# A change to a kernel

A Trainium2 kernel in raw Bass. Each change is traced through the code before it is run; then its result is given, and at the end why.

## The inputs

From the reference program:

~~~python
kernel_name = 'mk_conv_seq_d4_conv_nchw512_r4_7381de'
~~~

The reference program's inputs, by name, type and shape:

~~~text
x: float32 [16, 128, 16, 16]
L0_conv_w1: float32 [16, 256]
L0_conv_b1: float32 [16]
L0_conv_w2: float32 [128, 16]
L0_conv_b2: float32 [128]
L1_conv_reduce_w: float32 [64, 128]
L1_conv_reduce_b: float32 [64]
L1_conv_dw_w: float32 [64, 1, 3, 3]
L1_conv_dw_b: float32 [64]
L1_conv_bn_gamma: float32 [64]
L1_conv_bn_beta: float32 [64]
L1_conv_bn_mean: float32 [64]
L1_conv_bn_var: float32 [64]
L1_conv_gate_w1: float32 [8, 64]
L1_conv_gate_b1: float32 [8]
L1_conv_gate_w2: float32 [64, 8]
L1_conv_gate_b2: float32 [64]
L1_conv_temperature: float32 [8, 1, 1]
L1_conv_post_w: float32 [128, 128]
L1_conv_post_b: float32 [128]
L2_conv_gamma: float32 [128]
L2_conv_beta: float32 [128]
L2_conv_w_qkv: float32 [384, 128]
L2_conv_b_qkv: float32 [384]
L2_conv_w_proj: float32 [128, 128]
L2_conv_b_proj: float32 [128]
L3_conv_Wq: float32 [128, 128, 3, 3]
L3_conv_Wk: float32 [128, 128, 3, 3]
L3_conv_Wv: float32 [128, 128, 3, 3]
L3_conv_Wc: float32 [128, 128, 3, 3]
L3_conv_gamma: float32 [128]
L3_conv_beta: float32 [128]
~~~

## The kernel

This version passes the check below. Parts that the changes do not touch are left out, as marked.

~~~python
from contextlib import ExitStack
import numpy as np
import concourse.bass as bass
from concourse import mybir
N, C, H, W = 16, 128, 16, 16
HW = H * W
PAIRS = N // 2
PX = 2 * HW
P = 128
CH = HW // P
HID0 = 2 * C // 16
MID = C // 2
HID1 = MID // 8
HEADS = 8
DH = C // HEADS
SLOT = 32
QUADS = HEADS * SLOT // P
TAPS = 9
PW = W + 2
MIXES = 4
KH = 3
KC = KH * C
WC = MIXES * KC
POS = (2, 0, 1, 3)
HT = W // 2
GC = C // 32
GPX = P // N
BATCH = 4
BATCHES = HW // GPX // BATCH
L2_SCALE = DH ** -0.5
L3_SCALE = float(1.0 / np.sqrt(np.float32(C)))
FAR = -1e30
EARLY = ("xt", "sum_x", "energy", "e_min", "att0", "att0_inv", "att0t", "o0", "diff0", "hid0", "z0", "se", "x1", "red",
         "taps0", "taps1", "taps2")
PE_SLOTS = {"xt": 2, "hid1": 3, "z1": 4, "energy": 4, "xht": 5, "dft": 7, "att0t": 7, "o0": 9, "dot1": 9, "even": 11,
            "hid0": 13, "filt": 12, "z0": 14, "patt": 14, "y1": 15, "gsum": 17, "red": 19}
ACT_SLOTS = {"xr": 0, "xt": 2, "sum_x": 3, "hid1": 3, "z1": 4, "att0": 6, "att0t": 7, "ab": 7, "o0": 11, "even": 11, "att1": 11,
             "hid0": 13, "filt": 13, "z0": 14, "red": 19}
DVE_SLOTS = {"n2m": 1, "xh": 3, "xht": 5, "e_min": 5, "gate": 6, "att0_inv": 7, "logit1": 9, "att1_n": 12, "post_att": 14,
             "se": 16, "x2": 16, "x1": 17, "gvar": 17, "xn": 19, "taps0": 20, "taps1": 21, "taps2": 22}
POOL_SLOTS = {"rn": 1, "squares": 8, "diff0": 12, "grstd": 18}
SLOTS = 3 * HEADS
UNITS = 6
GROUPS = 6
CONV_NOW = (0, 0, 0, 0, 0, 0, 0, 0, 0, 0, 0, 0, 0, 2, 1, 3, 0, 3, 1, 2, 0, 3, 1, 2)
CONV_NEXT = (3, 3, 0, 3, 0, 3, 1, 3, 2, 0, 0, 0, 0, 0, 0, 0, 0, 0, 0, 0, 0, 0, 0, 0)
CONV_LAST = CONV_NOW
def conv_events(now, rest):
    both = now + rest
    done = [next((s for s in range(len(both)) if sum(both[:s + 1]) >= UNITS * (g + 1)), None) for g in range(GROUPS)]
    last = len(both) - 1
    copied = {done[2 * w]: w for w in range(3) if done[2 * w] is not None}
    summed = {min(done[2 * w] + 1, last): w for w in range(3) if done[2 * w] is not None}
    joined = {min(done[2 * w + 1] + 1, last): w for w in range(3) if done[2 * w + 1] is not None}
    return copied, summed, joined
EVENTS, EVENTS_LAST = conv_events(CONV_NOW, CONV_NEXT), conv_events(CONV_LAST, ())
BUSY_AHEAD, BUSY_EVEN, BUSY_PAIR_1 = 14, 5, {s: 3 for s in range(13)}
BUSY_PAIR_0 = {1: 6, 2: 6, 3: 6, 4: 6, **{s: 3 for s in range(5, 16)}, 16: 6, 17: 6, 18: 6, 19: 6}
BUSY_EARLY = {"xt": 5, "energy": 9, "att0t": 3, "o0": 8, "hid0": 2, "z0": 13, "red": 30}
BUSY_BOTH = {"hid1": 6, "energy": 2, "xht": 4, "att0t": 3, "dot1": 3, "even": 4, "hid0": 1, "patt": 3, "y1": 12, "gsum": 3, "red": 12}
BUSY_NORM = 34
MIX_SLOTS, SPLIT_SLOTS, WLOW_SLOTS = (None, 4, 13), (1, 9, 16), (2, 10, 19)
MIX3_SLOT, SPLIT3_SLOT, WLOW3_SLOT = 2, 6, 7
K_LOW_SLOTS, V_SLOT, HEADS_SLOT, PROJECT_SLOT, ONES_SLOT = (3, 4), 3, 4, 5, 5
WINDOW_SLOTS, ADD_SLOT, RESIDUAL_SLOT, HIGH_SLOTS, LOW_SLOTS = (8, 9), 6, 7, (10, 11), (11, 12)
LN_GROUPS = (slice(0, 2), slice(2, N))
UNITS_V = (2, 2, 2, 2, 2, 2)
UNITS_END = (2, 3, 3, 3, 7)
LAG = 1
OUT_SLOT = 2 * HEADS + 2
F32 = mybir.dt.float32
F32R = mybir.dt.float32r
ALU = mybir.AluOpType
ACT = mybir.ActivationFunctionType
X = mybir.AxisListType.X
XY = mybir.AxisListType.XY
SMALL = [("ident", P), ("lo_rows", 1), ("hi_rows", 1), ("one_row", 1), ("sign_b", 1),
# ... lines 78 to 90 left out
SMALL_W = _o
FIRST_W = AT["gw1"][0]
def program(nc, x, small, convs, out):
    with ExitStack() as ctx:
        def sb(name, shape, dt=F32):
            return ctx.enter_context(nc.sbuf_tensor(name, shape, dt))
        def sem(name):
            return ctx.enter_context(nc.semaphore(name))
        cst = sb("cst", [P, SMALL_W])
        def c(name, rows=P, r0=0):
            a, b = AT[name]
            return cst[r0:r0 + rows, a:b]
# ... lines 103 to 115 left out
        e_min = sb("e_min", [P, 2])
        att0_sum = sb("att0_sum", [P, 2])
        att0_inv = sb("att0_inv", [P, 2])
# ... lines 119 to 132 left out
        n2m = sb("n2m", [P, 1])
# ... lines 134 to 136 left out
        xh = xh_ab[:, 0:HW]
# ... lines 138 to 150 left out
        logit1 = sb("logit1", [P, P])
# ... lines 152 to 155 left out
        att1_n = sb("att1_n", [P, P])
# ... lines 157 to 160 left out
        post_att = sb("post_att", [P, C])
        x2 = sb("x2", [P, 2, HW])
        stats = sb("stats", [P, 2, 6])
        msq = sb("msq", [P, 2, 2])
        gmv = sb("gmv", [P, 2, 2])
# ... lines 166 to 188 left out
        windows = sb("windows", [P, 2, MIXES, H, HT])
        win_0 = sb("win_0", [P, 2, MIXES, 2, H + 2, HT], F32R)
        win_1 = sb("win_1", [P, 2, MIXES, 2, H + 2, HT], F32R)
        win_hi = [w[:, 0, :, :, :, :] for w in (win_0, win_1)]
        win_lo = [w[:, 1, :, :, :, :] for w in (win_0, win_1)]
# ... lines 194 to 223 left out
        bank = [ctx.enter_context(nc.psum_tensor(f"bank{n}", [P, 512], F32)) for n in range(8)]
        FRONT = (0, 1)
        S_BANK = 2
        ST_BANK = (3, 4)
        O_BANK = 5
        S2_BANK = 6
        CONV = 7
        def h_bank(m):
            return (S2_BANK, S_BANK)[m]
        def s_bank(n):
            if n % 2 == 0:
                return S2_BANK
            return O_BANK if n < HEADS else S_BANK
        def s_before(n):
            return max([k + 1 for k in range(n) if s_bank(k) == s_bank(n)], default=0)
# ... lines 239 to 257 left out
        gn_chain, gsum_done, gvar_done, grstd_done, xn_done = sem("gn_chain"), sem("gsum_done"), sem("gvar_done"), sem("grstd_done"), sem("xn_done")
        qk_done, v_done, qk_high, qk_low, v_copied = sem("qk_done"), sem("v_done"), sem("qk_high"), sem("qk_low"), sem("v_copied")
# ... lines 260 to 263 left out
        ht_done, ht_copied, proj_done, x3_done = sem("ht_done"), sem("ht_copied"), sem("proj_done"), sem("x3_done")
        x3_kept = sem("x3_kept")
        win_done, win_high, win_low = sem("win_done"), sem("win_high"), sem("win_low")
        group_done, first_copied, first_summed = sem("group_done"), sem("first_copied"), sem("first_summed")
        join_chain, joined = sem("join_chain"), sem("joined")
# ... lines 269 to 276 left out
        def tiled(t):
            return t[:, :].rearrange("p (t n x) -> p n t x", n=N, x=GPX)
        def batch(b):
            return slice(b * BATCH * P, (b + 1) * BATCH * P)
        def conv_bank(j, g):
            if isinstance(j, int) and j == PAIRS - 1 and g % 2:
                return ST_BANK[0]
            if isinstance(j, int) and j == PAIRS - 2 and g in (3, 5):
                return S2_BANK
            return CONV
        def win_slot(j):
            return 1 if isinstance(j, int) and j == PAIRS - 1 else 0
        def parts(table, s, early, late):
            return [(what, early if what in EARLY else late) for what, at in table.items()
                    if at == s and (early if what in EARLY else late) is not None]
        def conv_steps(kind, j, cj, s):
            if cj is None:
                return []
            if isinstance(j, int) and j == PAIRS - 1:
                now = EVENTS_LAST[kind]
            else:
                now = EVENTS[kind]
            steps = [(cj - 1, EVENTS[kind][s + SLOTS])] if s + SLOTS in EVENTS[kind] and not (isinstance(cj, int) and cj == 0) else []
            return steps + ([(cj, now[s])] if s in now else [])
        def make_windows(dve, src, dst):
            even, odd = src[:, :, :, 0:W:2], src[:, :, :, 1:W:2]
            dve.tensor_scalar(dst[:, 0, :, :, 0:1], odd[:, :, :, 0:1], -1.0, None, ALU.mult)
            dve.tensor_tensor(dst[:, 0, :, :, 1:HT], odd[:, :, :, 0:HT - 1], odd[:, :, :, 1:HT], ALU.subtract)
            half = dve.tensor_tensor(dst[:, 1, :, :, :], even, odd, ALU.add)
            dve.tensor_tensor(dst[:, 2, :, :, :], odd, even, ALU.subtract)
            dve.tensor_copy(dst[:, 3, :, :, HT - 1:HT], even[:, :, :, HT - 1:HT])
            return half, dve.tensor_tensor(dst[:, 3, :, :, 0:HT - 1], even[:, :, :, 0:HT - 1], even[:, :, :, 1:HT],
                                           ALU.subtract)
        def halves(t):
            return t[:, :, :].rearrange("p m (e k) -> p m e k", e=2)
        def after(eng, s, value):
            if not (isinstance(value, int) and value <= 0):
                eng.wait_ge(s, value)
# ... lines 315 to 322 left out
            def load_weights(k):
                if k:
                    sp.wait_ge(w_split, k)
                sp.dma_start(w_stage[:, :], convs[:, k * 3 * KC:(k + 1) * 3 * KC]).then_inc(wst_loaded, 16)
            def load_x(i):
                sp.wait_ge(xt_done, i)
                sp.wait_ge(o0_done, i)
                sp.wait_ge(sum_x_done, i)
                sp.wait_ge(diff0_done, i)
                sp.dma_start(x_in[:, :, :], x_d[:, bass.ds(2 * i, 2), :]).then_inc(x_loaded, 16)
            def store_x3(j):
                sp.wait_ge(x3_done, 2 * j + 2)
                sp.dma_start(out_d[:, bass.ds(2 * j, 2), :], x3_pair[:, :, :]).then_inc(x3_kept, 16)
# ... lines 336 to 355 left out
        def _(pool):
# ... lines 357 to 364 left out
            def mix_weights(k):
                g = [w_stage[:, x * KC:(x + 1) * KC] for x in range(3)]
                u1, u2 = w_mix[:, 0:KC], w_mix[:, KC:2 * KC]
                pool.wait_ge(wst_loaded, 16 * (k + 1))
                pool.tensor_tensor(u1, g[0], g[2], ALU.add).then_inc(w_mixed, 1)
                pool.wait_ge(w_mixed, 3 * k + 1)
                pool.tensor_tensor(u2, u1, g[1], ALU.subtract).then_inc(w_mixed, 1)
                pool.wait_ge(w_mixed, 3 * k + 2)
                pool.tensor_tensor(u1, u1, g[1], ALU.add).then_inc(w_mixed, 1)
            def weights_low(k, hi, lo):
                pool.wait_ge(w_split_hi, 2 * k + 2)
                pool.tensor_tensor(lo[:, 0:2 * KC], w_mix, hi[:, 0:2 * KC].bitcast(F32), ALU.subtract)
                for x in range(2):
                    o = (2 + x) * KC
                    ins = pool.tensor_tensor(lo[:, o:o + KC], w_stage[:, 2 * x * KC:(2 * x + 1) * KC],
                                             hi[:, o:o + KC].bitcast(F32), ALU.subtract)
                ins.then_inc(w_split, 1)
            def stage(what, i):
                if what == "diff0":
                    pool.wait_ge(o0_scaled, 2 * i + 2)
                    pool.wait_ge(x_loaded, 16 * i + 16)
                    pool.tensor_tensor(diff0[:, :, :], x_in[:, :, :], o0[:, :, :], ALU.subtract).then_inc(diff0_done, 1)
                if what == "rn":
                    pool.wait_ge(n2m_done, i + 1)
                    pool.tensor_tensor(rn[:, :], n2m[:, :], pow_half[:, 0:1], ALU.pow).then_inc(rn_done, 1)
                if what == "squares":
                    pool.wait_ge(ab_copied, i + 1)
# ... lines 392 to 395 left out
                if what == "grstd":
                    pool.wait_ge(gvar_done, i + 1)
                    pool.tensor_tensor(grstd[:, :], gvar[:, :], pow_half[:, 0:2], ALU.pow).then_inc(grstd_done, 1)
            def residual(i):
                pool.wait_ge(x2_done, 2 * i + 2)
                after(pool, x3_done, 2 * i)
                pool.tensor_tensor(x2_res[:, :, :].rearrange("p m x -> p (m x)"),
                                   x2[:, :, :].rearrange("p m x -> p (m x)"),
                                   proj_bias[:, :].to_broadcast([P, PX]), ALU.add).then_inc(x2_res_done, 1)
            def window_low(j, m):
                k = win_slot(j)
                pool.wait_ge(win_high, 2 * j + m + 1)
                pool.tensor_tensor(win_lo[k][:, :, m, 1:H + 1, :], windows[:, m, :, :, :],
                                   win_hi[k][:, :, m, 1:H + 1, :].bitcast(F32), ALU.subtract).then_inc(win_low, 1)
            def first_sum(j, w):
                pool.wait_ge(first_copied, 3 * j + w + 1)
                pool.tensor_tensor(first[:, 0, :], first[:, 0, :], first[:, 1, :], ALU.add).then_inc(first_summed, 1)
            def slots(j, late=None, early=None, cj=None):
                for s in range(SLOTS):
                    if s == RESIDUAL_SLOT:
                        residual(j)
                    if s == LOW_SLOTS[1] and not (isinstance(j, int) and j == 0):
                        window_low(j - 1, 1)
                    if cj is None and s in WLOW_SLOTS:
                        k = WLOW_SLOTS.index(s)
                        weights_low(k, w_hi[:, k, :], w_lo[:, k, :])
                    if cj is None and s in MIX_SLOTS:
                        mix_weights(MIX_SLOTS.index(s))
                    if isinstance(cj, int) and cj == 0 and s == MIX3_SLOT:
                        mix_weights(3)
                    if isinstance(cj, int) and cj == 0 and s == WLOW3_SLOT:
                        weights_low(3, w3_hi, w3_lo)
# ... lines 428 to 464 left out
            def low_half(i, s, h):
                pool.wait_ge(last_high, 4 * i + 2 * s + h + 1)
                for m in range(2):
                    ins = pool.tensor_tensor(win_lo[s][:, 2 * h:2 * h + 2, m, 1:H + 1, :],
                                             windows3[s][:, 2 * h:2 * h + 2, m, :, :],
                                             win_hi[s][:, 2 * h:2 * h + 2, m, 1:H + 1, :].bitcast(F32), ALU.subtract)
                ins.then_inc(last_low, 1)
# ... lines 472 to 480 left out
            def split_weights(k, hi):
                act.wait_ge(w_mixed, 3 * k + 3)
                act.activation(w_mix, w_mix, ACT.Copy, scale=0.5).then_inc(w_halved, 1)
                act.activation(hi[:, 2 * KC:].rearrange("p (x c) -> p x c", x=2),
                               w_stage[:, :].rearrange("p (x c) -> p x c", x=3)[:, 0:3:2, :],
                               ACT.Copy).then_inc(w_split_hi, 1)
                act.wait_ge(w_halved, k + 1)
                act.activation(hi[:, 0:2 * KC], w_mix, ACT.Copy).then_inc(w_split_hi, 1)
            def values(i):
                act.wait_ge(v_done, i + 1)
                act.activation(v_t[:, :, :, :, :].rearrange("p m k h w -> p (m k h) w")[:, :, 0:DH],
                               bank[S_BANK][:, :].rearrange("p (n d) -> p n d", d=DH), ACT.Copy).then_inc(v_copied, 1)
            def ones_rows(i):
                for q in range(QUADS):
                    act.wait_ge(qk_low, 4 * i + QUADS + q + 1)
                    act.activation(k_lo[:, q, :], k_lo[:, q, :].bitcast(F32), ACT.Identity, scale=c("hi_rows"),
                                   bias=c("one_row")).then_inc(k_rows, 1)
            def window_high(j, m):
                k = win_slot(j)
                if k == 0:
                    after(act, group_done, GROUPS * j)
                act.wait_ge(win_done, 2 * j + m + 1)
                act.activation(win_hi[k][:, :, m, 1:H + 1, :], windows[:, m, :, :, :], ACT.Copy).then_inc(win_high, 1)
            def first_copy(j, w):
                act.wait_ge(group_done, GROUPS * j + 2 * w + 1)
                if w or win_slot(j):
                    act.wait_ge(joined, 3 * j + w)
                act.activation(first[:, :, :].rearrange("p a x -> p (a x)"), bank[conv_bank(j, 2 * w)][:, :],
                               ACT.Copy).then_inc(first_copied, 1)
# ... lines 510 to 574 left out
            def o2_copy(j, g):
                act.wait_ge(pv_done, 2 * QUADS * j + g + 1)
                after(act, ot_done, 2 * j + g // QUADS)
                act.activation(o2[:, g % QUADS, :], bank[O_BANK][:, g % QUADS * HW:(g % QUADS + 1) * HW],
                               ACT.Copy).then_inc(o2_copied, 1)
            def h_copy(j, m):
                act.wait_ge(ht_done, 2 * j + m + 1)
                act.activation(h_c[:, m, :], bank[h_bank(m)][:, 0:HW], ACT.Copy).then_inc(ht_copied, 1)
            def qk_high_parts(i, what):
                for q in range(QUADS):
                    if what == "q":
                        act.wait_ge(qk_done, 4 * i + q + 1)
                        act.activation(q_hm[:, q, :], bank[FRONT[q]][:, :], ACT.Identity, bias=bq_lo[:, q:q + 1],
                                       scale=c("lo_rows")).then_inc(qk_high, 1)
                    else:
                        act.wait_ge(qk_done, 4 * i + QUADS + q + 1)
                        act.activation(k_hi[:, q, :], bank[ST_BANK[q]][:, :], ACT.Identity,
                                       bias=c("bk")[:, q:q + 1]).then_inc(qk_high, 1)
# ... lines 593 to 655 left out
            def v3t_copy(b):
                act.wait_ge(v3t_done, b + 1)
                if b >= 2:
                    act.wait_ge(virt_done, b - 1)
                act.activation(v3_t[:, b % 2, :, :], bank[2 + b % 2][:, :], ACT.Copy).then_inc(v3t_copied, 1)
# ... lines 661 to 708 left out
        def _(dve):
# ... lines 710 to 724 left out
            def stage(what, i):
# ... lines 726 to 744 left out
                if what in ("taps0", "taps1", "taps2"):
                    dve.wait_ge(red_copied, i + 1)
                    row = int(what[-1])
                    for t in range(3 * row, 3 * row + 3):
# ... lines 749 to 752 left out
                        else:
                            dve.wait_ge(dw_tap, TAPS * i + t)
                            dve.scalar_tensor_tensor(dwa, tap, wt, dwa, ALU.mult,
                                                     ALU.add).then_inc(dw_tap, 1)
                if what == "n2m":
                    dve.wait_ge(n2_done, i + 1)
                    dve.tensor_scalar(n2m[:, :], n2[:, :], 1e-24, None, ALU.max).then_inc(n2m_done, 1)
                if what == "xh":
                    dve.wait_ge(rn_done, i + 1)
                    dve.tensor_scalar(xh, xr[:, :], rn[:, :], None, ALU.mult).then_inc(xh_done, 1)
                    dve.wait_ge(n2m_done, i + 1)
                    dve.tensor_tensor(nrm[:, :], n2m[:, :], rn[:, :], ALU.mult).then_inc(xh_done, 1)
                if what == "xht":
                    dve.wait_ge(xht_done, i + 1)
                    dve.tensor_copy(xh_t[:, :, :].rearrange("p k c -> p (k c)"), bank[1][:, 0:HW]).then_inc(xht_copied, 1)
                if what == "gate":
                    dve.wait_ge(z1_exp, i + 1)
                    dve.tensor_scalar(z1p[:, :], z1[:, :], 1.0, None, ALU.add).then_inc(z1_chain, 1)
                    dve.wait_ge(z1_chain, 3 * i + 1)
                    dve.reciprocal(gate1[:, :], z1p[:, :]).then_inc(z1_chain, 1)
                    dve.wait_ge(z1_chain, 3 * i + 2)
                    dve.tensor_tensor(fscale[:, :], gate1[:, :], n2m[:, :], ALU.mult).then_inc(z1_chain, 1)
                if what == "logit1":
                    if isinstance(i, int) and i == 0:
                        dve.wait_ge(cst2_loaded, 16)
                    dve.wait_ge(dot1_done, i + 1)
                    dve.scalar_tensor_tensor(logit1[:, :], bank[1][:, HW:HW + P], c("temp"), c("mask1"), ALU.mult,
                                             ALU.add).then_inc(logit1_done, 1)
                    dve.wait_ge(logit1_done, i + 1)
                    dve.tensor_reduce(nmax1[:, :], logit1[:, :], X, ALU.max, negate=True).then_inc(nmax1_done, 1)
                if what == "att1_n":
                    dve.wait_ge(att1_exp, i + 1)
                    dve.reciprocal(att1_inv[:, :], att1_sum[:, :]).then_inc(att1_chain, 1)
                    dve.wait_ge(att1_chain, 2 * i + 1)
                    dve.tensor_scalar(att1_n[:, :], att1[:, :], att1_inv[:, :], None, ALU.mult).then_inc(att1_chain, 1)
                if what == "post_att":
                    dve.wait_ge(patt_done, i + 1)
                    dve.wait_ge(xh_done, 2 * i + 2)
                    dve.tensor_scalar(post_att[:, :], bank[1][:, 0:C], nrm[:, :], None, ALU.mult).then_inc(patt_copied, 1)
                if what == "x2":
                    dve.wait_ge(y1_done, i + 1)
                    dve.wait_ge(x1_done, 2 * i + 2)
                    after(dve, x2_res_done, i)
                    for m in range(2):
                        dve.scalar_tensor_tensor(x2[:, m, :], bank[1 - m][:, 0:HW], c("post_b"), x1[:, m, :],
                                                 ALU.add, ALU.add).then_inc(x2_done, 1)
                    for m in range(2):
                        dve.wait_ge(x2_done, 2 * i + m + 1)
                        dve.bn_stats(stats[:, m, :], x2[:, m, :]).then_inc(gn_chain, 1)
                    dve.wait_ge(gn_chain, 7 * i + 2)
                    dve.tensor_tensor(msq[:, :, :], halves(stats)[:, :, :, 1], halves(stats)[:, :, :, 1],
                                      ALU.mult).then_inc(gn_chain, 1)
                    dve.wait_ge(gn_chain, 7 * i + 3)
                    dve.scalar_tensor_tensor(halves(stats)[:, :, :, 2], halves(stats)[:, :, :, 2], 2.0 / HW,
                                             msq[:, :, :], ALU.mult, ALU.add).then_inc(gn_chain, 1)
                if what == "gvar":
                    dve.wait_ge(gsum_done, i + 1)
                    dve.tensor_copy(gmv[:, :, :].rearrange("p m k -> p (m k)"), bank[1][:, 0:4]).then_inc(gn_chain, 1)
                    dve.wait_ge(gn_chain, 7 * i + 5)
                    dve.tensor_tensor(gm2[:, :], gmv[:, :, 0], gmv[:, :, 0], ALU.mult).then_inc(gn_chain, 1)
                    dve.wait_ge(gn_chain, 7 * i + 6)
                    dve.tensor_tensor(gm2[:, :], gmv[:, :, 1], gm2[:, :], ALU.subtract).then_inc(gn_chain, 1)
                    dve.wait_ge(gn_chain, 7 * i + 7)
                    dve.tensor_scalar(gvar[:, :], gm2[:, :], 1e-5, None, ALU.add).then_inc(gvar_done, 1)
                if what == "xn":
                    dve.wait_ge(grstd_done, i + 1)
                    dve.tensor_scalar(ga[:, :], grstd[:, :], c("gn_gamma"), None, ALU.mult).then_inc(xn_done, 1)
                    dve.wait_ge(xn_done, 5 * i + 1)
                    dve.tensor_tensor(gma[:, :], gmv[:, :, 0], ga[:, :], ALU.mult).then_inc(xn_done, 1)
                    dve.wait_ge(xn_done, 5 * i + 2)
                    dve.tensor_scalar(gb[:, :], gma[:, :], -1.0, c("gn_beta"), ALU.mult, ALU.add).then_inc(xn_done, 1)
                    dve.wait_ge(xn_done, 5 * i + 3)
                    for m in range(2):
                        dve.tensor_scalar(xn[:, m, :], x2[:, m, :], ga[:, m:m + 1], gb[:, m:m + 1], ALU.mult,
                                          ALU.add).then_inc(xn_done, 1)
            def qk_low_parts(i, what, quads=range(QUADS)):
                for q in quads:
                    if what == "q":
                        dve.wait_ge(qk_high, 4 * i + q + 1)
                        dve.scalar_tensor_tensor(q_hl[:, q, :], bank[FRONT[q]][:, :], c("bq")[:, q:q + 1],
                                                 q_hm[:, q, :].bitcast(F32), ALU.add, ALU.subtract).then_inc(qk_low, 1)
                    else:
                        dve.wait_ge(qk_high, 4 * i + QUADS + q + 1)
                        dve.scalar_tensor_tensor(k_lo[:, q, :], bank[ST_BANK[q]][:, :], c("bk")[:, q:q + 1],
                                                 k_hi[:, q, :].bitcast(F32), ALU.add, ALU.subtract).then_inc(qk_low, 1)
            def join_max(j, m):
                dve.wait_ge(maxt_done, 2 * j + m + 1)
                if m:
                    dve.wait_ge(st_done, 2 * HEADS * j + HEADS)
                dve.scalar_tensor_tensor(q_max[:, :, :], q_hl[:, :, m * HW:(m + 1) * HW].bitcast(F32), c("hi_rows"),
                                         bank[ST_BANK[1]][:, :].rearrange("p (q x) -> p q x", q=QUADS),
                                         ALU.mult, ALU.add).then_inc(maxt_copied, 1)
            def row_max(j, n):
                m, h = n // HEADS, n % HEADS
                dve.wait_ge(s_done, 2 * HEADS * j + n + 1)
                col = SLOT * (h % 4) + DH
                dve.tensor_reduce(nmax2[:, m, :, h // 4, col:col + 1],
                                  bank[s_bank(n)][:, :].rearrange("p (k s) -> p k s", k=CH), X, ALU.max,
                                  negate=True).then_inc(s_max, 1)
            def normalise(j, m):
                out_h = bank[S_BANK][:, :].rearrange("p (n w) -> p n w", w=SLOT)
                dve.wait_ge(ot_done, 2 * j + m + 1)
                dve.reciprocal(den2[:, :, :].rearrange("p k h -> p (k h)"), out_h[:, :, DH]).then_inc(den_done, 1)
                dve.wait_ge(den_done, 2 * j + m + 1)
                dve.tensor_tensor(h_t[:, :, :].rearrange("p k (h d) -> p (k h) d", d=DH), out_h[:, :, 0:DH],
                                  den2[:, :, :].rearrange("p k h -> p (k h)").unsqueeze(2)
                                  .to_broadcast([P, CH * HEADS, DH]), ALU.mult).then_inc(h_scaled, 1)
            def add_x2(j, m):
                dve.wait_ge(proj_done, 2 * j + m + 1)
                dve.wait_ge(x2_res_done, j + 1)
                after(dve, x3_kept, 16 * j)
                dve.tensor_tensor(x3_pair[:, m, :], bank[h_bank(m)][:, HW:2 * HW], x2_res[:, m, :],
                                  ALU.add).then_inc(x3_done, 1)
            def make_window(j, m):
                dve.wait_ge(x3_done, 2 * j + m + 1)
                after(dve, win_low, 2 * j)
                make_windows(dve, x3_pair[:, m:m + 1, :].rearrange("p m (h w) -> p m h w", w=W),
                             windows[:, m, :, :, :].unsqueeze(2))[1].then_inc(win_done, 1)
            def window_low(j, m):
                k = win_slot(j)
                dve.wait_ge(win_high, 2 * j + m + 1)
                dve.tensor_tensor(win_lo[k][:, :, m, 1:H + 1, :], windows[:, m, :, :, :],
                                  win_hi[k][:, :, m, 1:H + 1, :].bitcast(F32), ALU.subtract).then_inc(win_low, 1)
            def join(j, w):
                second = bank[conv_bank(j, 2 * w + 1)]
                out = tiled(qkv3[w])[:, bass.ds(2 * j, 2), :, :].rearrange("p n (h e) t -> p n h e t", e=2)
                dve.wait_ge(first_summed, 3 * j + w + 1)
                dve.wait_ge(group_done, GROUPS * j + 2 * w + 2)
                dve.tensor_tensor(first[:, 1, :], first[:, 1, :], second[:, 0:HW], ALU.subtract).then_inc(join_chain, 1)
                for e in range(2):
                    if e:
                        dve.wait_ge(join_chain, 3 * j + w + 1)
                    ins = dve.tensor_tensor(out[:, :, :, e, :], first[:, e, :].rearrange("p (n h t) -> p n h t", n=2, t=HT),
                                            second[:, e * HW:(e + 1) * HW].rearrange("p (n h t) -> p n h t", n=2, t=HT),
                                            (ALU.add, ALU.subtract)[e])
                ins.then_inc(joined, 1)
            def slots(j, late=None, early=None, cj=None):
                before = not (isinstance(j, int) and j == 0)
                for s in range(SLOTS):
                    for k, w in conv_steps(2, j, cj, s):
                        join(k, w)
                    if s in (HEADS, 2 * HEADS):
                        join_max(j, s // HEADS - 1)
                    if s < 2 * HEADS:
                        row_max(j, s)
                    if s in K_LOW_SLOTS:
                        qk_low_parts(j, "k", (K_LOW_SLOTS.index(s),))
                    if s in WINDOW_SLOTS and before:
                        make_window(j - 1, WINDOW_SLOTS.index(s))
                    if s == ADD_SLOT and before:
                        add_x2(j - 1, 1)
                    if s == LOW_SLOTS[0] and before:
                        window_low(j - 1, 0)
                    if s == OUT_SLOT:
                        normalise(j, 0)
                    if s == OUT_SLOT + 2:
                        add_x2(j, 0)
                    if s == OUT_SLOT + 3 and late is None:
                        make_window(j, 0)
                        window_low(j, 0)
                    for what, i in parts(DVE_SLOTS, s, early, late):
                        stage(what, i)
# ... lines 915 to 940 left out
            for b in range(BATCHES + 1):
                if b < BATCHES:
# ... lines 943 to 946 left out
                    dve.scalar_tensor_tensor(logits, bank[b % 2][:, :].rearrange("p (g x) -> p g x", g=BATCH),
                                             L3_SCALE, mask, ALU.mult, ALU.add).then_inc(logit3_done, 1)
                    dve.wait_ge(logit3_done, b + 1)
                    dve.tensor_reduce(nmax3[:, b % 2, :], logits, X, ALU.max, negate=True).then_inc(nmax3_done, 1)
                a = b - 1
                if a >= 0:
# ... lines 953 to 958 left out
            for b in range(BATCHES):
                if b >= 2:
                    dve.wait_ge(tot3_done, b - 1)
                for k, (source, ready) in enumerate(((virt[:, batch(b)], virt_copied), (sq3[b % 2], sq3_done))):
                    dve.wait_ge(ready, b + 1)
                    dve.tensor_reduce(sum3[:, b % 2, k, :], source.rearrange("p (g n x) -> p n g x", n=N, x=GPX), XY,
                                      ALU.add).then_inc(sum3_done, 1)
            dve.wait_ge(tot3_done, BATCHES)
            dve.tensor_copy(tmv3[:, :, :].rearrange("p k n -> p (k n)"), bank[0][:, 0:2 * N]).then_inc(ln_chain, 1)
# ... lines 968 to 971 left out
            def factors(g):
                cols = LN_GROUPS[g]
                dve.wait_ge(rstd3_done, g + 1)
                dve.tensor_scalar(la[:, cols], rstd3[:, cols], c("ln_gamma"), None, ALU.mult).then_inc(ln_chain, 1)
                dve.wait_ge(ln_chain, 2 * g + 3)
                dve.tensor_tensor(lma[:, cols], tmv3[:, 0, cols], la[:, cols], ALU.mult).then_inc(ln_chain, 1)
                dve.wait_ge(ln_chain, 2 * g + 4)
                dve.tensor_scalar(lb[:, cols], lma[:, cols], -1.0, c("ln_beta"), ALU.mult, ALU.add).then_inc(ln_ready, 1)
            def last_windows(i, s):
                dve.wait_ge(act3_done, 4 * i + 2 * s + 2)
                after(dve, last_low, 4 * i + 2 * s - 2)
                for half in make_windows(dve, act3[s], windows3[s]):
                    half.then_inc(last_win, 1)
            def first_low(h):
                dve.wait_ge(last_high, h + 1)
                for m in range(2):
                    ins = dve.tensor_tensor(win_lo[0][:, 2 * h:2 * h + 2, m, 1:H + 1, :],
                                            windows3[0][:, 2 * h:2 * h + 2, m, :, :],
                                            win_hi[0][:, 2 * h:2 * h + 2, m, 1:H + 1, :].bitcast(F32), ALU.subtract)
                ins.then_inc(last_low, 1)
# ... lines 992 to 1024 left out
        def _(pe):
            mm, tr = pe.matmul, pe.transpose
            ident = c("ident")
            def product(w, slot, dst, g, k):
                hi, lo = (w_hi[:, w, :], w_lo[:, w, :]) if w < 3 else (w3_hi, w3_lo)
                mix, row = 2 * (g % 2) + k // KH, k % KH
                o = POS[mix] * KC + row * C
                hi, lo = hi[:, o:o + C], lo[:, o:o + C]
                x_hi, x_lo = [t[slot][:, mix, :, row:row + H, :] for t in (win_hi, win_lo)]
                dst = dst[:, k // KH * HW:(k // KH + 1) * HW]
                mm(dst, hi, x_hi, start=(row == 0), stop=False)
                mm(dst, hi, x_lo, start=False, stop=False)
                return mm(dst, lo, x_hi, start=False, stop=(row == KH - 1))
            def keep_busy(n, unused=O_BANK):
                for _ in range(n):
                    mm(bank[unused][:, 0:HW], ones_r[:, :], ones_r[:, :].unsqueeze(1).to_broadcast([P, 2, P]),
                       start=True, stop=True)
            def stage(what, i):
# ... lines 1043 to 1105 left out
                if what == "dot1":
                    pe.wait_ge(ab_copied, i + 1)
                    pe.wait_ge(b_signed_done, i + 1)
                    mm(bank[1][:, HW:HW + P], ab[:, 0, :], ab[:, 0, :], start=True, stop=False)
                    mm(bank[1][:, HW:HW + P], ab[:, 1, :], b_signed[:, :], start=False, stop=True).then_inc(dot1_done, 1)
                if what == "even":
                    pe.wait_ge(logit1_done, i + 1)
                    mm(bank[1][:, 0:HW], ab[:, 0, :], c("even_a"), start=True, stop=False)
                    mm(bank[1][:, 0:HW], ab[:, 1, :], c("even_b"), start=False, stop=True).then_inc(even_done, 1)
                if what == "filt":
                    pe.wait_ge(squares_done, 2 * i + 2)
                    pe.wait_ge(even_copied, i + 1)
                    mm(bank[1][:, HW:2 * HW], ab_sq[:, 0, :], c("inv_aa"), start=True, stop=False)
                    mm(bank[1][:, HW:2 * HW], ab_sq[:, 1, :], c("inv_bb"), start=False, stop=False)
                    mm(bank[1][:, HW:2 * HW], a_times_b[:, :], c("inv_ab"), start=False, stop=True).then_inc(filt_done, 1)
                if what == "patt":
                    pe.wait_ge(att1_chain, 2 * i + 2)
                    pe.wait_ge(filt_scaled, i + 1)
                    mm(bank[1][:, 0:C], att1_n[:, :], c("post1"), start=True, stop=True).then_inc(patt_done, 1)
                if what == "y1":
                    pe.wait_ge(patt_copied, i + 1)
                    pe.wait_ge(z0_exp, i + 1 if isinstance(i, int) and i == PAIRS - 1 else i + 2)
                    for m in range(2):
                        r0 = m * MID
                        mm(bank[1 - m][:, 0:HW], post_att[r0:r0 + MID, :], even[r0:r0 + MID, :], start=True, stop=False)
                        ins = mm(bank[1 - m][:, 0:HW], c("post2", MID, r0), filt[r0:r0 + MID, :], start=False, stop=True)
                    ins.then_inc(y1_done, 1)
                if what == "gsum":
                    pe.wait_ge(gn_chain, 7 * i + 4)
                    mm(bank[1][:, 0:4], c("group"), halves(stats)[:, :, 0, 1:3], start=True, stop=False)
                    mm(bank[1][:, 0:4], c("group"), halves(stats)[:, :, 1, 1:3], start=False, stop=True).then_inc(gsum_done, 1)
            def project(i, what, quads=range(QUADS), early=None):
                xn_all = xn[:, :, :].rearrange("p m x -> p (m x)")
                if what == "q":
                    pe.wait_ge(xn_done, 5 * i + 5)
                    if early is not None:
                        pe.wait_ge(z0_exp, early + 1)
                        pe.wait_ge(red_copied, early + 1)
                if what in "qk":
                    for q in quads:
                        if what == "k":
                            after(pe, st_exp, 2 * HEADS * i - QUADS + 1 + q)
                        dst = bank[(FRONT if what == "q" else ST_BANK)[q]][:, :]
                        mm(dst, c("w" + what)[:, q * P:(q + 1) * P], xn_all, start=True, stop=True).then_inc(qk_done, 1)
                if what == "v":
                    after(pe, h_scaled, 2 * i)
                    for m in range(2):
                        for k in range(CH):
                            o = (m * CH + k) * C
                            ins = mm(bank[S_BANK][:, o:o + C], xn[:, m, k * P:(k + 1) * P], c("wv"), start=True, stop=True)
                    ins.then_inc(v_done, 1)
            def scores(j, n):
                if n in (0, 4):
                    pe.wait_ge(qk_low, 4 * j + n // 4 + 1)
                    pe.wait_ge(qk_high, 4 * j + QUADS + n // 4 + 1)
                if s_before(n):
                    pe.wait_ge(s_max, 2 * HEADS * j + s_before(n))
                elif s_bank(n) == S_BANK:
                    pe.wait_ge(v_copied, j + 1)
                    after(pe, x3_done, 2 * j)
                elif s_bank(n) == O_BANK:
                    after(pe, o2_copied, 2 * QUADS * j)
                else:
                    after(pe, x3_done, 2 * j - 1)
            def scores_pair(j, n):
                for x in (n, n + 1):
                    scores(j, x)
                for k in range(CH):
                    for x in (n, n + 1):
                        m, h = x // HEADS, x % HEADS
                        r = slice(SLOT * (h % 4), SLOT * (h % 4) + SLOT)
                        ins = mm(bank[s_bank(x)][:, k * HW:(k + 1) * HW],
                                 q_hl[r, h // 4, m * HW + k * P:m * HW + (k + 1) * P],
                                 k_hi[r, h // 4, m * HW:(m + 1) * HW], start=True, stop=True)
                        if k == CH - 1:
                            ins.then_inc(s_done, 1)
            def scores_t_pair(j, n):
                m = n // HEADS
                if n % HEADS == 0:
                    pe.wait_ge(maxt_copied, 2 * j + m + 1)
                if n:
                    pe.wait_ge(st_exp, 2 * HEADS * j + n)
                else:
                    pe.wait_ge(k_rows, 2 * j + 2)
                for k in range(CH):
                    key = slice(m * HW + k * P, m * HW + (k + 1) * P)
                    for low in range(2):
                        for h in (n % HEADS, n % HEADS + 1):
                            r = slice(SLOT * (h % 4), SLOT * (h % 4) + SLOT)
                            dst = bank[ST_BANK[h % 2]][:, k * HW:(k + 1) * HW]
                            if low:
                                ins = mm(dst, k_lo[r, h // 4, key], q_max[r, h // 4, :], start=False, stop=True)
                            else:
                                mm(dst, k_hi[r, h // 4, key], q_hl[r, h // 4, m * HW:(m + 1) * HW], start=True, stop=False)
                            if low and k == CH - 1:
                                ins.then_inc(st_done, 1)
            def maxima_t(j, m):
                pe.wait_ge(s_max, 2 * HEADS * j + HEADS * (m + 1))
                if m:
                    pe.wait_ge(st_exp, 2 * HEADS * j + HEADS)
                else:
                    pe.wait_ge(qk_low, 4 * j + 2 * QUADS)
                for q in range(QUADS):
                    for k in range(CH):
                        o = q * HW + k * P
                        ins = tr(bank[ST_BANK[1]][:, o:o + P], nmax2[:, m, k, q, :], ident)
                ins.then_inc(maxt_done, 1)
            def values(j, g):
# ... lines 1214 to 1216 left out
                if g == 0:
                    pe.wait_ge(v_copied, j + 1)
                    pe.wait_ge(s_max, 2 * HEADS * j + HEADS)
                for k in range(CH):
# ... lines 1221 to 1225 left out
            def result_t(j, m):
                pe.wait_ge(o2_copied, 2 * QUADS * j + QUADS * (m + 1))
                if m:
                    pe.wait_ge(h_scaled, 2 * j + 1)
                else:
                    pe.wait_ge(s_max, 2 * HEADS * (j + 1))
                for k in range(CH):
                    for quad in range(QUADS):
                        o = k * HW + quad * P
                        ins = tr(bank[S_BANK][:, o:o + P], o2[:, quad, k * P:(k + 1) * P], ident)
                ins.then_inc(ot_done, 1)
            def heads_t(j, m):
                pe.wait_ge(h_scaled, 2 * j + m + 1)
                if m and not (isinstance(j, int) and j == PAIRS - 1):
                    pe.wait_ge(v_copied, j + 2)
                for k in range(CH):
                    ins = tr(bank[h_bank(m)][:, k * P:(k + 1) * P], h_t[:, k, :], ident)
                ins.then_inc(ht_done, 1)
            def project_out(j, m):
                pe.wait_ge(ht_copied, 2 * j + m + 1)
                mm(bank[h_bank(m)][:, HW:2 * HW], c("wproj"), h_c[:, m, :], start=True, stop=True).then_inc(proj_done, 1)
            def convolve(j, u0, u1):
                last_pair = isinstance(j, int) and j == PAIRS - 1
                for u in range(u0, u1):
                    g, k = divmod(u, UNITS)
                    if u == 0:
                        pe.wait_ge(win_low, 2 * j + 2)
                        if not last_pair:
                            after(pe, joined, 3 * j)
                    if k == 0 and g % 2 == 0 and isinstance(j, int) and j == 0:
                        pe.wait_ge(w_split, g // 2 + 1)
                    if k == 0 and g and not last_pair:
                        if conv_bank(j, g) == S2_BANK:
                            pe.wait_ge(x3_done, 2 * PAIRS - 1)
                            after(pe, joined, 3 * j + 2 if g == 5 else 0)
                        elif conv_bank(j, g - 1) == S2_BANK:
                            pe.wait_ge(first_copied, 3 * j + 2)
                        elif g % 2:
                            pe.wait_ge(first_copied, 3 * j + g // 2 + 1)
                        else:
                            pe.wait_ge(joined, 3 * j + g // 2)
                    if k == 0 and g >= 2 and last_pair:
                        pe.wait_ge(joined if g % 2 else first_copied, 3 * j + g // 2)
                    ins = product(g // 2, win_slot(j), bank[conv_bank(j, g)][:, :], g, k)
                    if k == UNITS - 1:
                        ins.then_inc(group_done, 1)
            def slots(j, late=None, early=None, cj=None):
# ... lines 1273 to 1276 left out
                for s in range(SLOTS):
# ... lines 1278 to 1307 left out
                    for what, i in parts(PE_SLOTS, s, early, late):
                        if what == "even" and left:
                            pe.wait_ge(joined, 3 * cj)
                            keep_busy(BUSY_EVEN, CONV)
                        stage(what, i)
# ... lines 1313 to 1352 left out
            def tile(b, g):
                return slice((b * BATCH + g) * P, (b * BATCH + g + 1) * P)
            def v3_transposed(b):
                if b == 0:
                    pe.wait_ge(joined, 3 * PAIRS)
                if b >= 2:
                    pe.wait_ge(v3t_copied, b - 1)
                for g in range(BATCH):
                    ins = tr(bank[2 + b % 2][:, g * C:(g + 1) * C], v3[:, tile(b, g)], ident)
                ins.then_inc(v3t_done, 1)
            def attended(a):
                pe.wait_ge(att3t_copied, a + 1)
                pe.wait_ge(v3t_copied, a + 1)
                if a >= 2:
                    pe.wait_ge(sq3_done, a - 1)
                for g in range(BATCH):
                    ins = mm(bank[6 + a % 2][:, g * P:(g + 1) * P], v3_t[:, a % 2, g, :], att3_t[:, tile(a, g)],
                             start=True, stop=True)
                ins.then_inc(virt_done, 1)
# ... lines 1372 to 1407 left out
            def last_convs(i):
                for s in range(2):
                    after(pe, y_done, 2 * i + s - 1)
                    for g in range(2):
                        pe.wait_ge(last_low, 4 * i + 2 * s + g + 1)
                        for k in range(UNITS):
                            ins = product(3, s, bank[2 * s + g][:, :], g, k)
                    ins.then_inc(last_conv, 1)
# ... lines 1416 to 1451 left out
_OUT = ((N, C, H, W), "float32")
def kernel(**inputs):
# ... lines 1454 to 1495 left out
    ap = {k: nc.dram_tensor(k, v.shape, _mybir.dt.from_np(v.dtype), kind="ExternalInput").ap()
          for k, v in arrays.items()}
    out = nc.dram_tensor("out", _OUT[0], _mybir.dt.from_np(_np.dtype(_OUT[1])), kind="ExternalOutput").ap()
# ... lines 1499 to 1502 left out
~~~

## The check

Each version is built for the chip and then run in the instruction-level simulator with its race detector on. The run must end, and the outputs must be finite and agree with the reference within bounds. A version can fail by a data race, a semaphore race, a deadlock, NaN or inf, wrong values, a read of memory that it has not written, or a refusal by the build. The simulator fills memory that was never written with NaN and refuses most reads of bytes that still belong to an earlier tile. The race detector takes semaphore waits and drains, with what follows from them, as order. Queue order serves between TensorE's matmuls and transposes, except in the row-tile case below; on another engine it does not order a compute instruction's write after an earlier compute instruction's read, whatever the distance. It also counts as data races, when nothing orders them, two engines on one PSUM bank and 32-partition quadrant, reads included; two matmuls from different row tiles of one tiling mode into one bank and quadrant; and two Pool instructions in which different Q7 cores both read or both write the same 16 partitions, the cores being counted from each operand's start partition. A wait on an engine's compute instruction covers its earlier compute instructions. Most reads of SBUF or PSUM bytes last written under another tensor's name are refused, padding included.

## Change 1, to the kernel above

~~~diff
--- before.py
+++ after.py
@@ -36,22 +36,23 @@
             "hid0": 13, "filt": 12, "z0": 14, "patt": 14, "y1": 15, "gsum": 17, "red": 19}
 ACT_SLOTS = {"xr": 0, "xt": 2, "sum_x": 3, "hid1": 3, "z1": 4, "att0": 6, "att0t": 7, "ab": 7, "o0": 11, "even": 11, "att1": 11,
              "hid0": 13, "filt": 13, "z0": 14, "red": 19}
-DVE_SLOTS = {"n2m": 1, "xh": 3, "xht": 5, "e_min": 5, "gate": 6, "att0_inv": 7, "logit1": 9, "att1_n": 12, "post_att": 14,
+DVE_SLOTS = {"n2m": 1, "xh": 3, "xht": 5, "e_min": 5, "att0_inv": 7, "logit1": 9, "gate": 11, "att1_n": 12, "post_att": 14,
              "se": 16, "x2": 16, "x1": 17, "gvar": 17, "xn": 19, "taps0": 20, "taps1": 21, "taps2": 22}
 POOL_SLOTS = {"rn": 1, "squares": 8, "diff0": 12, "grstd": 18}
 SLOTS = 3 * HEADS
 UNITS = 6
 GROUPS = 6
-CONV_NOW = (0, 0, 0, 0, 0, 0, 0, 0, 0, 0, 0, 0, 0, 2, 1, 3, 0, 3, 1, 2, 0, 3, 1, 2)
-CONV_NEXT = (3, 3, 0, 3, 0, 3, 1, 3, 2, 0, 0, 0, 0, 0, 0, 0, 0, 0, 0, 0, 0, 0, 0, 0)
+CONV_NOW = (0, 0, 0, 0, 0, 0, 0, 0, 0, 0, 0, 0, 0, 3, 0, 3, 0, 3, 0, 3, 0, 3, 1, 2)
+CONV_NEXT = (6, 0, 0, 6, 0, 0, 6, 0, 0, 0, 0, 0, 0, 0, 0, 0, 0, 0, 0, 0, 0, 0, 0, 0)
 CONV_LAST = CONV_NOW
+JOIN_SLOTS = {1: SLOTS + 2, 2: SLOTS + 9}
 def conv_events(now, rest):
     both = now + rest
     done = [next((s for s in range(len(both)) if sum(both[:s + 1]) >= UNITS * (g + 1)), None) for g in range(GROUPS)]
     last = len(both) - 1
     copied = {done[2 * w]: w for w in range(3) if done[2 * w] is not None}
     summed = {min(done[2 * w] + 1, last): w for w in range(3) if done[2 * w] is not None}
-    joined = {min(done[2 * w + 1] + 1, last): w for w in range(3) if done[2 * w + 1] is not None}
+    joined = {max(min(done[2 * w + 1] + 1, last), JOIN_SLOTS.get(w, 0)): w for w in range(3) if done[2 * w + 1] is not None}
     return copied, summed, joined
 EVENTS, EVENTS_LAST = conv_events(CONV_NOW, CONV_NEXT), conv_events(CONV_LAST, ())
 BUSY_AHEAD, BUSY_EVEN, BUSY_PAIR_1 = 14, 5, {s: 3 for s in range(13)}
@@ -61,7 +62,7 @@
 BUSY_NORM = 34
 MIX_SLOTS, SPLIT_SLOTS, WLOW_SLOTS = (None, 4, 13), (1, 9, 16), (2, 10, 19)
 MIX3_SLOT, SPLIT3_SLOT, WLOW3_SLOT = 2, 6, 7
-K_LOW_SLOTS, V_SLOT, HEADS_SLOT, PROJECT_SLOT, ONES_SLOT = (3, 4), 3, 4, 5, 5
+K_LOW_SLOTS, V_SLOT, HEADS_SLOT, PROJECT_SLOT, ONES_SLOT = (3, 4), 2, 4, 5, 5
 WINDOW_SLOTS, ADD_SLOT, RESIDUAL_SLOT, HIGH_SLOTS, LOW_SLOTS = (8, 9), 6, 7, (10, 11), (11, 12)
 LN_GROUPS = (slice(0, 2), slice(2, N))
 UNITS_V = (2, 2, 2, 2, 2, 2)
@@ -283,6 +284,8 @@
                 return ST_BANK[0]
             if isinstance(j, int) and j == PAIRS - 2 and g in (3, 5):
                 return S2_BANK
+            if g == 4 and not (isinstance(j, int) and j > PAIRS - 3):
+                return S_BANK
             return CONV
         def win_slot(j):
             return 1 if isinstance(j, int) and j == PAIRS - 1 else 0
@@ -402,11 +405,6 @@
                 pool.tensor_tensor(x2_res[:, :, :].rearrange("p m x -> p (m x)"),
                                    x2[:, :, :].rearrange("p m x -> p (m x)"),
                                    proj_bias[:, :].to_broadcast([P, PX]), ALU.add).then_inc(x2_res_done, 1)
-            def window_low(j, m):
-                k = win_slot(j)
-                pool.wait_ge(win_high, 2 * j + m + 1)
-                pool.tensor_tensor(win_lo[k][:, :, m, 1:H + 1, :], windows[:, m, :, :, :],
-                                   win_hi[k][:, :, m, 1:H + 1, :].bitcast(F32), ALU.subtract).then_inc(win_low, 1)
             def first_sum(j, w):
                 pool.wait_ge(first_copied, 3 * j + w + 1)
                 pool.tensor_tensor(first[:, 0, :], first[:, 0, :], first[:, 1, :], ALU.add).then_inc(first_summed, 1)
@@ -414,8 +412,6 @@
                 for s in range(SLOTS):
                     if s == RESIDUAL_SLOT:
                         residual(j)
-                    if s == LOW_SLOTS[1] and not (isinstance(j, int) and j == 0):
-                        window_low(j - 1, 1)
                     if cj is None and s in WLOW_SLOTS:
                         k = WLOW_SLOTS.index(s)
                         weights_low(k, w_hi[:, k, :], w_lo[:, k, :])
@@ -807,7 +803,8 @@
                                              msq[:, :, :], ALU.mult, ALU.add).then_inc(gn_chain, 1)
                 if what == "gvar":
                     dve.wait_ge(gsum_done, i + 1)
-                    dve.tensor_copy(gmv[:, :, :].rearrange("p m k -> p (m k)"), bank[1][:, 0:4]).then_inc(gn_chain, 1)
+                    dve.tensor_reduce(gmv[:, :, :], bank[1][:, 0:8].rearrange("p (m e k) -> p m k e", m=2, e=2), X,
+                                      ALU.add).then_inc(gn_chain, 1)
                     dve.wait_ge(gn_chain, 7 * i + 5)
                     dve.tensor_tensor(gm2[:, :], gmv[:, :, 0], gmv[:, :, 0], ALU.mult).then_inc(gn_chain, 1)
                     dve.wait_ge(gn_chain, 7 * i + 6)
@@ -901,8 +898,8 @@
                         make_window(j - 1, WINDOW_SLOTS.index(s))
                     if s == ADD_SLOT and before:
                         add_x2(j - 1, 1)
-                    if s == LOW_SLOTS[0] and before:
-                        window_low(j - 1, 0)
+                    if s in LOW_SLOTS and before:
+                        window_low(j - 1, LOW_SLOTS.index(s))
                     if s == OUT_SLOT:
                         normalise(j, 0)
                     if s == OUT_SLOT + 2:
@@ -1132,8 +1129,7 @@
                     ins.then_inc(y1_done, 1)
                 if what == "gsum":
                     pe.wait_ge(gn_chain, 7 * i + 4)
-                    mm(bank[1][:, 0:4], c("group"), halves(stats)[:, :, 0, 1:3], start=True, stop=False)
-                    mm(bank[1][:, 0:4], c("group"), halves(stats)[:, :, 1, 1:3], start=False, stop=True).then_inc(gsum_done, 1)
+                    mm(bank[1][:, 0:8], c("group"), halves(stats)[:, :, :, 1:3], start=True, stop=True).then_inc(gsum_done, 1)
             def project(i, what, quads=range(QUADS), early=None):
                 xn_all = xn[:, :, :].rearrange("p m x -> p (m x)")
                 if what == "q":
@@ -1162,6 +1158,7 @@
                     pe.wait_ge(s_max, 2 * HEADS * j + s_before(n))
                 elif s_bank(n) == S_BANK:
                     pe.wait_ge(v_copied, j + 1)
+                    after(pe, first_copied, 3 * (j - 1))
                     after(pe, x3_done, 2 * j)
                 elif s_bank(n) == O_BANK:
                     after(pe, o2_copied, 2 * QUADS * j)
@@ -1260,6 +1257,10 @@
                             after(pe, joined, 3 * j + 2 if g == 5 else 0)
                         elif conv_bank(j, g - 1) == S2_BANK:
                             pe.wait_ge(first_copied, 3 * j + 2)
+                        elif conv_bank(j, g) == S_BANK:
+                            pe.wait_ge(v_copied, j + 3)
+                        elif conv_bank(j, g - 1) == S_BANK:
+                            pe.wait_ge(joined, 3 * j + 2)
                         elif g % 2:
                             pe.wait_ge(first_copied, 3 * j + g // 2 + 1)
                         else:
~~~

### Trace

**Step 1. Hunks in order.**
- `DVE_SLOTS`: `gate` goes from slot 6 to 11 (`z1p`, `gate1`, `fscale`).
- `CONV_NOW`/`CONV_NEXT` become new unit counts; `JOIN_SLOTS` sets a floor under the `join` slots of w=1 and w=2.
- `V_SLOT` goes from 3 to 2.
- `conv_bank`: g=4 goes to `S_BANK` (bank 2), except for integer j of 6 or 7.
- Pool loses `window_low`; DVE does both halves at slots 11 and 12 (`win_lo`, `win_low`).
- `gvar` and `gsum`: one matmul writes 8 columns of bank 1, and a DVE reduce replaces the copy.
- `scores`: new wait on `first_copied` before the first `S_BANK` score.
- `convolve`: waits for g=4 (`v_copied`) and g=5 (`joined`).

**Step 2. Does the new schedule still issue 36 units, and when?** `CONV_NOW` gives 3 at each of slots 13, 15, 17, 19, 21, then 1 and 2: 18. `CONV_NEXT` gives 6 at slots 0, 3 and 6: 18. The cumulative counts are 6 at slot 15, 12 at 19, 18 at 23, 24 at 24, 30 at 27 and 36 at 30. So group 3 is at slot 0 of the next pass, group 4 at slot 3, group 5 at slot 6. Copies fall at 15, 23 and 27, sums at 16, 24 and 28, joins at 20, max(25, 26)=26 and max(31, 33)=33. All keys differ. In `EVENTS_LAST` groups 3 to 5 have `None` and drop out. The tables are consistent.

**Step 3. Which pair is convolved in which pass?** DVE calls `make_window(j - 1, ...)` at slots 8 and 9 and the lows at 11 and 12, and units start at 13. Pass j therefore starts the convolution of pair j-1 and finishes that of pair j-2 at slots 0, 3 and 6. The new wait agrees: `pe.wait_ge(v_copied, j + 3)` for conv pair j-2 means v of pass j has been copied. With `V_SLOT` at 2, that v is issued before slot 3. Whether ACT issues its v copy before its slot-3 `first_copy` lies in the omitted `slots`, so no deadlock is claimed.

**Step 4. The gsum/gvar pair.** `halves(stats)[:, :, :, 1:3]` walks (m, e, k) as 2×2×2 = 8 values, matching 8 PSUM columns. One matmul with `start=True` fills them. The reduce views them as `"p (m e k) -> p m k e"` and sums over e into `gmv[P, 2, 2]`, the sum that the two old accumulating matmuls made. `tensor_reduce` has one PSUM input, fp32, output in SBUF, and runs on VectorE, which may read PSUM. The increment on `gn_chain` stays one, so thresholds 7i+5 onward keep. Legal and equal.

**Step 5. window_low on DVE.** `dve.wait_ge(win_high, 2 * j + m + 1)` stays. The high parts are at ACT slots 10 and 11, the lows at 11 and 12. `win_low` still gains two per pair, and convolve's `win_low, 2 * j + 2` is met before slot 13. `make_window` waits `win_low` at 2j, which now comes from its own engine's earlier instructions. The removed Pool block carried only the `win_high` wait, and DVE's copy has it.

**Step 6. gate at slot 11.** `filt` on ACT sits at 13 and on PE at 12, `n2m` is rewritten only at slot 1, and the `z1_exp` wait remains. ACT's use of `fscale` is in omitted lines; the printed slots leave the order DVE 11, ACT 13 intact.

**Step 7. CONV bank reuse.** Group 5 follows group 3 in bank 7, and `pe.wait_ge(joined, 3 * j + 2)` covers the w=1 join that reads group 3. Group 3 waits `first_copied, 3 * j + 2`, covering group 2's copy. The next pair's group 0 waits `after(pe, joined, 3 * j)`. First, middle and last symbolic trips share these values. Bank 7 is protected.

**Step 8. Who else uses bank 2 around slot 3?** `h_bank(1)` is `S_BANK`. In pass j the tail of pair j-1 still runs: `add_x2(j - 1, 1)` at DVE slot 6 reads `bank[h_bank(m)][:, HW:2 * HW]`, so `heads_t(j-1, 1)` and `project_out(j-1, 1)` fall before it, with `HEADS_SLOT` 4 and `PROJECT_SLOT` 5. With m=1, `heads_t` waits `h_scaled, 2 * j + m + 1` and `v_copied, j + 2`. For pair j-1 these are 2j and j+1.

Numbers for j=2: conv pair 0, group 4, waits `v_copied >= 3` and writes all 512 columns of bank 2. `heads_t(1, 1)` waits `h_scaled >= 4` and `v_copied >= 3` and writes columns 0:256 of bank 2. Both are released by the same event. ACT's `first_copy(0, 2)` waits `group_done >= 5` and `joined >= 2` and reads the whole of `bank[conv_bank(j, 4)]`, bank 2.

Is `heads_t(1, 1)` ordered after that copy? Its own two waits are not raised by it: `h_scaled` at 4 is `normalise(1, 1)`, whose result v of pair 2 already waited for, and `v_copied` at 3 precedes group 4 itself. PE order puts the heads write after group 4's writes, but says nothing about ACT's read.

**Step 9. Could another PE wait between slots 3 and 4 close it?** The new `after(pe, first_copied, 3 * (j - 1))` belongs to the first `S_BANK` score, n=9. It needs scores reaching n=9, whereas heads comes at slot 4. Even if issued ahead of its DVE slot, the (8, 9) pair waits on scores of earlier slots: `s_before(8)` is 7, so `s_max` up to head 6, DVE slot 6. Group 5's `joined, 3 * j + 2` is at slot 6 and covers w=1 only. Scores at this stage wait on `s_max`, `qk_low` and `qk_high`, none of which needs the w=2 copy. `st_exp` for this pass starts after head 8's maxima.

The stage `z1` at PE slot 4 may wait on ACT's `hid1` at slot 3, but its place relative to `heads_t` is in omitted lines. The diff adds no wait there.

**Step 10. The opposite order.** Suppose the omitted `slots` placed heads before group 4. Then group 4, waiting only `v_copied`, would overwrite bank 2 while ACT's `h_copy` or, with the projection ahead of group 4 too, DVE's `add_x2(j-1, 1)` may still read it; `x3_done` is not among its waits. Either order lacks a wait. The Trainium skill's PSUM page says hardware does not arbitrate when TensorE writes and ScalarE reads one bank and quadrant: it is a collision error. All 128 partitions are shared here.

**Step 11. Weighing.** The arithmetic changes, window lows and bank 7 hold. Bank 2 is shared by conv group 4 and the second-half heads/projection of the next pair, and the printed lines order neither `first_copy(·, 2)` against `heads_t(·, 1)` nor the reverse. The detector should report this on the first pass that finishes a convolution. Wrong values could follow, but the race is met first. A hang through ACT's order is less likely. The forecast is a data race on PSUM bank 2.

Verdict before the run: it fails with a data race (chance of passing: 14 in 100).

### Result

The version failed with a data race.

~~~text
PsumBankConflict: PSUM bank conflict (core 0): Activation READ(bank2) and the earlier PE WRITE(bank2) both use PSUM bank 2, partitions 0-31, and nothing orders them: the earlier instruction is PE instruction #819 and engine Activation is only synchronized with PE instructions through #812.
Prior Instruction I-3826 :  PE Matmult out=[dt.float32@bank2_set+128:[[512, 128], [1, 128]]] in=[dt.float32@cst_set:[[3923, 128], [1, 128]], dt.float32@h_t_set+128:[[256, 128], [1, 128]]] start_tensor_calc=True stop_tensor_calc=True is_transpose=True tile_size=(128, 128) tile_position=(0, 0)  update:S[ht_done]++1
Current Instruction I-726 : ACT Activation wait:S[joined]>=R[Activation_tmp_723] out=[dt.float32@first_set:[[512, 128], [1, 512]]] in=[dt.float32@bank2_set:[[512, 128], [1, 512]], 0, 1, 0] func=ActivationFunctionType.Copy  update:S[first_copied]++1
~~~

## Trying a fix

Steps 8 and 9 found it. PE #819 is a `heads_t(j, 1)` transpose into bank 2 from `h_t`. The Activation copy into `first` waits on `joined` and is `first_copy(j - 1, 2)`; it is synchronized only through PE #812. `heads_t` needs `first_copied` at 3*j.

~~~diff
--- before.py
+++ after.py
@@ -1236,4 +1236,5 @@
                 if m and not (isinstance(j, int) and j == PAIRS - 1):
                     pe.wait_ge(v_copied, j + 2)
+                    after(pe, first_copied, 3 * j)
                 for k in range(CH):
                     ins = tr(bank[h_bank(m)][:, k * P:(k + 1) * P], h_t[:, k, :], ident)
~~~

Copy w=2 of pair j-1 raises `first_copied` to 3*j, so both transposes and the projection behind them follow ACT's read. Pair 0 skips the wait; pair 7 needs none, since pair 6 keeps group 4 in bank 7. The copy needs `joined` from DVE slot 2 and group 4 from PE slot 3, so a hang arises only if an omitted ACT or PE order puts heads work first. A second fault in the moved joins or `V_SLOT` remains possible. Chance of passing: 82 in 100.

The patched version passed the check.

The pass confirms that the wait closes the race, with no deadlock and no second fault showing in the omitted orders; the patched version was not run on a chip. It cures the fault and keeps group 4 in `S_BANK`. It gives up the overlap of ACT's copy with the `heads_t(j, 1)` transposes. The n=9 score's own `first_copied` wait now looks redundant, which no run tested alone.

## Why change 1 failed

The deciding rule is in the check, and the Trainium skill's page "PSUM — Partial Sum Buffer" agrees: a TensorE write and a ScalarE read of one bank and quadrant need an order between them. Before the change `conv_bank` never returned bank 2, so no `first_copy` read the bank that `heads_t(j, 1)` writes. A chip would be harmed too: the copy could collide, or read transposed heads instead of group 4.

The trace in hindsight. Step 8 decided it, and step 9 rightly showed that the n=9 wait comes too late.

Step 9 is false at "starts after head 8's maxima": `maxima_t(j, 0)` waits for `s_max` at 16j + 8, which is heads 0 to 7.

Step 9 left the place of `heads_t` in the omitted `slots` open, and step 10 supposed the opposite order. The message settles the order on PE: the copy waits for group 4 through `group_done`, yet Activation is synchronized with PE only through #812, so group 4 lies before the heads' #819. Nothing orders #819 against the copy. The opposite order was not run. The patched version passes with one wait added in `heads_t` and none in group 4, so step 10's missing `x3_done` wait did not matter in the order that ran. Step 11's "first pass that finishes a convolution" is not shown by the message.

To carry over. When a result is moved to another PSUM bank, list every other use of that bank, reads by other engines included. Check that each is ordered either before the moved result is written or after it is read, by a wait or an explicit drain, by what earlier waits imply, or, between TensorE's own matmuls and transposes (the row-tile case apart), by queue order. A wait that orders only a later use leaves the first one open.
